# A change to a kernel

A Trainium2 kernel in raw Bass. Each change is traced through the code before it is run; then its result is given, and at the end why.

## The inputs

From the reference program:

~~~python
kernel_name = 'mk_xattn_seq_d2_seqx_r4_8f3493'
~~~

The reference program's inputs, by name, type and shape:

~~~text
x: float32 [2, 1024, 256]
ctx_768: float32 [2, 77, 192]
mask_BxS_bf0: bool [2, 1024]
mask_BxS2_bf0: bool [2, 77]
L0_xattn_ln1_g: float32 [256]
L0_xattn_ln1_b: float32 [256]
L0_xattn_ln2_g: float32 [256]
L0_xattn_ln2_b: float32 [256]
L0_xattn_ln3_g: float32 [256]
L0_xattn_ln3_b: float32 [256]
L0_xattn_sa_wq: float32 [256, 1024]
L0_xattn_sa_wk: float32 [256, 1024]
L0_xattn_sa_wv: float32 [256, 1024]
L0_xattn_sa_wo: float32 [1024, 256]
L0_xattn_sa_bo: float32 [256]
L0_xattn_ca_wq: float32 [256, 1024]
L0_xattn_ca_wk: float32 [192, 1024]
L0_xattn_ca_wv: float32 [192, 1024]
L0_xattn_ca_wo: float32 [1024, 256]
L0_xattn_ca_bo: float32 [256]
L0_xattn_ff_w1: float32 [256, 2048]
L0_xattn_ff_b1: float32 [2048]
L0_xattn_ff_w2: float32 [1024, 256]
L0_xattn_ff_b2: float32 [256]
L1_xattn_ln1_w: float32 [256]
L1_xattn_ln1_b: float32 [256]
L1_xattn_qkv_w: float32 [256, 768]
L1_xattn_qkv_b: float32 [768]
L1_xattn_proj_w: float32 [256, 256]
L1_xattn_proj_b: float32 [256]
L1_xattn_ln2_w: float32 [256]
L1_xattn_ln2_b: float32 [256]
L1_xattn_q_w: float32 [256, 256]
L1_xattn_q_b: float32 [256]
L1_xattn_k_w: float32 [192, 256]
L1_xattn_k_b: float32 [256]
L1_xattn_v_w: float32 [192, 256]
L1_xattn_v_b: float32 [256]
L1_xattn_out_w: float32 [256, 256]
L1_xattn_out_b: float32 [256]
L1_xattn_ln3_w: float32 [256]
L1_xattn_ln3_b: float32 [256]
L1_xattn_mlp1_w: float32 [256, 1024]
L1_xattn_mlp1_b: float32 [1024]
L1_xattn_mlp2_w: float32 [1024, 256]
L1_xattn_mlp2_b: float32 [256]
~~~

## The kernel

This version passes the check below. Parts that the changes do not touch are left out, as marked.

~~~python
from contextlib import ExitStack
import concourse.bass as bass
from concourse import mybir
F32 = mybir.dt.float32
F32R = mybir.dt.float32r
BF16 = mybir.dt.bfloat16
U8 = mybir.dt.uint8
ALU = mybir.AluOpType
ACT = mybir.ActivationFunctionType
AX = mybir.AxisListType
P = 128
B, T, D = 2, 1024, 256
TC, DC = 77, 192
NT = B * T
# ... lines 15 to 17 left out
HEADS = 16
# ... lines 19 to 22 left out
HALF = 512
# ... lines 24 to 26 left out
    for dst, src, sem in prefetch:
# ... lines 28 to 39 left out
    def __init__(self, sem, n=0):
        self.sem, self.n = sem, n
# ... lines 42 to 46 left out
def thin_attention(nc, name, ctx, hT, ident, key_low, causal_rows, w):
    G, dh, SLOT = 4, 16, 64
# ... lines 49 to 51 left out
    PAIRS = G // 2
# ... lines 53 to 55 left out
    NBANK = 3
# ... lines 57 to 76 left out
    assert len(set(maxima)) == PAIRS * len(top)
# ... lines 78 to 96 left out
    def width(item):
        return 2 if item[0] == "m" else 1
    def places():
# ... lines 100 to 103 left out
        for i, item in order:
            for k in range(width(item)):
                slot[i, item, k] = len(slot)
        return slot
    PLACE = places()
    def filled(i, item, k=0):
        return PLACE[i, item, k] + 1
    def unit(i, s):
        return i * NB + s
# ... lines 113 to 118 left out
    q_top, k_top = [right(n, [P, B, PAIRS, T], F32R) for n in ("q_top", "k_top")]
# ... lines 120 to 124 left out
    m_parts = right("m_parts", [P, G, QT])
    m_turned = right("m_turned", [G * QT, P], F32R)
    den = right("den", [P, 2, 32])
    recip = right("recip", [P, T])
    rows = recip[:, 0:2 * P].rearrange("p (s n) -> p s n", s=2)
    den_out = nc.dram_tensor(f"{name}_den_out", (NI, G, T), F32).ap()
    front_ps = []
    qk_in, v_in, rows_in = sem("qk_in"), sem("v_in"), sem("rows_in")
    low_in = [sem(f"low_in{b}") for b in range(B)]
    row_in = sem("row_in")
    cleared = sem("cleared")
    zeroed, emptied = sem("zeroed"), sem("emptied")
    front_full = sem("front_full")
    hi_done = sem("hi_done")
    drained = sem("drained")
    top_in = [sem(f"top_in{b}") for b in range(B)]
    stack_in = [sem(f"stack_in{b}") for b in range(B)]
    max_in = sem("max_in")
    joined = sem("joined")
    parted = sem("parted")
    score_full = sem("score_full")
    exp_done = sem("exp_done")
    selected = sem("selected")
    pv_done = sem("pv_done")
    out_taken = sem("out_taken")
    den_in = sem("den_in")
    inverted = sem("inverted")
    den_stored = sem("den_stored")
    recip_in = sem("recip_in")
    scaled = sem("scaled")
    NTOP, NSTACK, NMAX = 2 * G, 6 * G, G
    def head(j):
        return j // 2, SLOT * (j % 2)
    def sync_early(sp):
        with nc.allow_non_contiguous_dma("columns of groups of heads"):
            for kd in range(KD):
                for s in range(2):
                    sp.dma_start(wqk[:, kd, :, s, :], w["qkv"][:, kd, s * D:(s + 1) * D].rearrange(
                        "p (g n) -> p g n", g=NG)).then_inc(qk_in, DMA)
            for s in range(2):
                sp.dma_start(bqk[s * 64:s * 64 + 64, :], w["bias"][s * D:(s + 1) * D, :].rearrange(
                    "(g n) o -> n (g o)", g=NG)).then_inc(qk_in, DMA)
            for u in range(2):
                sp.dma_start(rows[u * SLOT:(u + 1) * SLOT], causal_rows).then_inc(rows_in, DMA)
            sp.dma_start(wv[:], w["qkv"][:, :, 2 * D:3 * D]).then_inc(v_in, DMA)
            sp.dma_start(bv[:], w["bias_row"][:, 2 * D:3 * D].to_broadcast((P, D))).then_inc(v_in, DMA)
            def load_keys(b):
                sp.wait_ge(cleared, b + 1)
                for base in (0, SLOT):
                    sp.dma_start(k_top[base + KEY:base + KEY + 1, b, :, :].bitcast(F32),
# ... lines 175 to 189 stand in the diff
                pe.wait_ge(qk_in, DMA * 6)
            at = b * T + item[1] * PW
            for kd in range(KD):
                mm = pe.matmul(fr[:, 0:PW], wqk[:, kd, g].rearrange("p s n -> p (s n)"), hT[:, kd, at:at + PW],
                               start=(kd == 0), stop=(kd == KD - 1))
        elif kind == "v":
            if item[1] == 0:
                pe.wait_ge(v_in, DMA * 2)
            for t in range(2):
                at = (item[1] * 2 + t) * P
                for kd in range(KD):
                    mm = pe.matmul(fr[:, t * D:(t + 1) * D], hT[:, kd, at:at + P], wv[:, kd, :],
                                   start=(kd == 0), stop=(kd == KD - 1))
        elif kind == "m":
            _, r, f = item
            if item == maxima[0]:
# ... lines 206 to 212 stand in the diff
                split = n - P if k0 + n == (qt + 1) * P else n
                for lo_k, hi_k, rows_of in ((0, split, CAUSAL), (split, n, KD_ROWS)):
                    if lo_k == hi_k:
                        continue
                    for u in range(2):
                        base = SLOT * u
                        mm = pe.matmul(bank(i, item, u)[:, c0 + lo_k:c0 + hi_k],
                                       q_top[base:base + rows_of, b, r, at],
                                       k_top[base:base + rows_of, b, r, k0 + lo_k:k0 + hi_k],
                                       start=True, stop=True, skip_group_check=True)
                        if u == 0 and n_seg == len(top[f]) - 1 and hi_k == n:
                            mm.then_inc(front_full, 1)
                c0 += n
        else:
            pe.wait_ge(parted, 2 * (i + 1))
            mm = pe.transpose(fr[0:G * QT, 0:P], m_parts[:].rearrange("p g t -> p (g t)"), ident[:])
        mm.then_inc(front_full, 1)
    def high(act, i, item):
        if item[0] != "p":
            return
        g, b = divmod(i, B)
        if i >= 2:
            act.wait_ge(stack_in[b], DMA * NSTACK * (i // B))
            act.wait_ge(top_in[b], DMA * NTOP * (i // B))
        act.wait_ge(front_full, filled(i, item))
        at = slice(item[1] * PW, (item[1] + 1) * PW)
        nc.scalar.activation(hi[:, b, at], front_ps[PLACE[i, item, 0] % NBANK][:, 0:PW], ACT.Identity,
                             bias=bqk[:, g:g + 1]).then_inc(hi_done, 1)
    def clear(act, b):
        for dst, n in ((q_top, 0), (k_top, 1)):
            ins = nc.scalar.activation(
                dst[:, b].rearrange("p r (t n) -> p (r t) n", n=P),
                rows[:, n, :].unsqueeze(1).to_broadcast((P, PAIRS * KT, P)), ACT.Identity)
        ins.then_inc(cleared, 1)
    def drain(dve, i, item):
        kind = item[0]
        g, b = divmod(i, B)
        fr = [front_ps[PLACE[i, item, k] % NBANK] for k in range(width(item))]
        if kind == "p":
            at = slice(item[1] * PW, (item[1] + 1) * PW)
            dve.wait_ge(hi_done, NPROJ * i + item[1] + 1)
            dve.scalar_tensor_tensor(out=lo[:, b, at], in0=fr[0][:, 0:PW], scalar=bqk[:, g:g + 1],
                                     in1=hi[:, b, at].bitcast(F32), op0=ALU.add, op1=ALU.subtract).then_inc(drained, 1)
        elif kind == "v":
            if item[1] == 0:
                dve.wait_ge(v_in, DMA * 2)
                dve.wait_ge(zeroed, 1)
            dve.wait_ge(front_full, filled(i, item))
            vb, t = divmod(item[1] * 2, KT)
            dst = v_buf[:, vb, t:t + 2, 0:HEADS * VW].rearrange("p t (j d) -> p t j d", d=VW)[:, :, :, 0:dh]
            bias = bv[:].rearrange("p (j d) -> p j d", d=dh).unsqueeze(1).to_broadcast((P, 2, HEADS, dh))
            dve.tensor_tensor(dst, fr[0][:].rearrange("p (t j d) -> p t j d", t=2, d=dh), bias,
                              ALU.add).then_inc(drained, 1)
        elif kind == "m":
# ... lines 267 to 270 left out
            for u in range(2):
                dve.wait_ge(front_full, filled(i, item, u))
                j = 2 * r + u
                if segs == 1:
                    dve.tensor_reduce(mx[:, b, j, place:place + 1], fr[u][:, 0:n], AX.X, ALU.max).then_inc(drained, 1)
                else:
                    dve.tensor_reduce(mx[:, b, j, place:place + 9:8],
                                      fr[u][:, 0:2 * n].rearrange("p (s n) -> p s n", s=2), AX.X,
                                      ALU.max).then_inc(drained, 1)
            if item == LAST_M:
                join(dve, i, b)
        else:
# ... lines 283 to 285 left out
            dve.tensor_copy(m_turned[:], fr[0][0:G * QT, 0:P]).then_inc(drained, 1)
    def join(dve, i, b):
        dve.wait_ge(drained, filled(i, LAST_M, 1))
# ... lines 289 to 297 left out
    def load_top(pool, i):
        b = i % B
        pool.wait_ge(drained, filled(i, ("p", NPROJ - 1)))
# ... lines 301 to 325 left out
    def run(oT, w_out, prefetch):
        with ExitStack() as own:
# ... lines 328 to 331 left out
            q_stack, k_stack = [sb(n, [P, B, PAIRS, T], F32R) for n in ("q_stack", "k_stack")]
            p_buf = sb("p_buf", [P, NPB, G, HALF])
            front_ps[:] = [ps(f"front{i}", [P, HALF]) for i in range(NBANK)]
            score_ps = [ps(f"score{i}", [P, 2, HALF]) for i in range(PAIRS)]
            out_ps = ps("out", [P, HALF])
            with nc.Block() as block:
                @block.sync
                def _(sp):
                    def load_stack(i):
                        b = i % B
                        sp.wait_ge(drained, filled(i, ("p", NPROJ - 1)))
                        if i >= 2:
                            sp.wait_ge(score_full, unit(i - 2, NB) * PAIRS)
# ... lines 345 to 353 left out
                    def load_max(i):
                        b = i % B
                        sp.wait_ge(drained, filled(i, ("t",)))
                        for j in range(G):
                            r, base = head(j)
                            sp.dma_start(q_stack[base + 3 * dh:base + 3 * dh + 1, b, r, :].bitcast(F32),
                                         m_turned[j * QT:(j + 1) * QT, :].bitcast(F32)).then_inc(max_in, DMA)
                    with nc.allow_non_contiguous_dma("columns of groups of heads"):
                        load_stack(0)
                        for base in (0, SLOT):
                            one = base + 3 * dh
                            sp.dma_start(k_stack[one:one + 1].rearrange("p b r t -> p (b r) t").bitcast(F32),
                                         key_low[B:B + 1, :].unsqueeze(1).to_broadcast((1, B * PAIRS, T))).then_inc(row_in, DMA)
                            sp.dma_start(q_stack[one + 1:one + 2].rearrange("p b r t -> p (b r) t").bitcast(F32),
                                         key_low[B:B + 1, :].unsqueeze(1).to_broadcast((1, B * PAIRS, T))).then_inc(row_in, DMA)
                            for b in range(B):
                                sp.dma_start(k_stack[one + 1:one + 2, b, :, :].bitcast(F32),
                                             key_low[b:b + 1, :].unsqueeze(1).to_broadcast((1, PAIRS, T))).then_inc(row_in, DMA)
                        load_max(0)
                        sp.wait_ge(emptied, 1)
                        fetch_early(sp, prefetch)
                        for i in range(NI):
                            if i + 1 < NI:
                                load_stack(i + 1)
                                load_max(i + 1)
                @block.tensor
                def _(pe):
                    def scores(i, s):
                        b = i % B
                        if (i, s) == (0, 0):
                            pe.wait_ge(row_in, DMA * 8)
                        if s == 0:
                            pe.wait_ge(stack_in[b], DMA * NSTACK * (i // B + 1))
                            pe.wait_ge(max_in, DMA * NMAX * (i + 1))
                        for r in range(PAIRS):
                            if unit(i, s) >= 1:
                                pe.wait_ge(exp_done, (unit(i, s) - 1) * PAIRS + r + 1)
                            c0 = 0
                            for kt, q0, n in bins[s]:
                                for u in range(2):
                                    base = SLOT * u
                                    mm = pe.matmul(score_ps[r][:, u, c0:c0 + n], k_stack[base:base + KS, b, r, kt * P:(kt + 1) * P],
                                                   q_stack[base:base + KS, b, r, q0:q0 + n], start=True, stop=True,
                                                   skip_group_check=True)
                                c0 += n
                            mm.then_inc(score_full, 1)
                    def weighted(i, s):
                        g, b = divmod(i, B)
                        h = 0 if s < LOWER else 1
                        if s in (0, LOWER) and (i, h) != (0, 0):
# ... lines 404 to 412 stand in the diff
                                at = VW * (G * g + j)
                                mm = pe.matmul(out_ps[32 * j:32 * j + 32, q0 - h * HALF:q0 - h * HALF + n], v_buf[:, b, kt, at:at + 32],
                                               p_buf[:, unit(i, s) % NPB, j, c0:c0 + n], start=(s in (0, LOWER)),
                                               stop=(s in (LOWER - 1, NB - 1)), skip_group_check=True)
                            c0 += n
                        mm.then_inc(pv_done, 1)
                    for i, item in late:
                        made(pe, i, item)
                    for i in range(NI):
                        for s in range(NB):
                            todo = [(i + ahead, item) for ahead, item in lanes[s] if i + ahead < NI]
                            firsts = [e for e in todo if e[1][0] == "m"][:1]
                            scores(i, s)
                            for e in firsts:
                                made(pe, *e)
                            if s >= 1:
                                weighted(i, s - 1)
                            elif i >= 1:
                                weighted(i - 1, NB - 1)
                            for e in todo:
                                if e not in firsts:
                                    made(pe, *e)
                    weighted(NI - 1, NB - 1)
                @block.scalar
                def _(act):
                    def exponent(i, s, r):
                        n = unit(i, s)
                        act.wait_ge(score_full, n * PAIRS + r + 1)
                        if n >= NPB:
                            act.wait_ge(pv_done, n - NPB + 1)
                        cols = sum(seg[2] for seg in bins[s])
                        nc.scalar.activation(p_buf[:, n % NPB, 2 * r:2 * r + 2, 0:cols], score_ps[r][:, :, 0:cols], ACT.Exp,
                                             scale=SCALE).then_inc(exp_done, 1)
                    def take(i, h):
                        g, b = divmod(i, B)
                        act.wait_ge(pv_done, unit(i, (LOWER, NB)[h]))
                        at = slice(b * T + h * HALF, b * T + (h + 1) * HALF)
                        nc.scalar.activation(oT[:, g, at], out_ps[:], ACT.Identity).then_inc(out_taken, 1)
                    for i in range(NI):
                        for s in range(NB):
                            for r in range(PAIRS):
                                exponent(i, s, r)
                            if s == 0 and i >= 1:
                                take(i - 1, 1)
                            if s == LOWER:
                                take(i, 0)
                            for ahead, item in lanes[s]:
                                if i + ahead < NI:
                                    high(act, i + ahead, item)
                    take(NI - 1, 1)
# ... lines 463 to 474 left out
                def _(pool):
# ... lines 476 to 479 left out
                    for i in range(NI):
                        for s in range(NB):
                            if on_diagonal[s]:
                                n = unit(i, s)
                                for r in range(PAIRS):
                                    pool.wait_ge(exp_done, n * PAIRS + r + 1)
# ... lines 486 to 504 left out
        for i, item in early[slot]:
# ... lines 506 to 514 left out
        for i, item in early[slot]:
# ... lines 516 to 519 left out
        for i, item in early[slot]:
# ... lines 521 to 541 left out
    return Beside(front_ps, NBANK, sync=sync_early, tensor=tensor_early, scalar=scalar_early, vector=vector_early,
                  gpsimd=gpsimd_early), run, finish
def wide_attention(nc, name, hT, ident, ones, w, oT, spare):
    G, dh = 2, 64
# ... lines 546 to 548 left out
    STEPS = HALVES * KT
    UNITS = STEPS // 2
    NPB = 4
    NBANK = 3
# ... lines 553 to 583 left out
    items = {item for u in range(UNITS) for _, item in lanes[u]}
    assert items - {("den", 0), ("den", 1)} == set(first_front) | {item for u in range(UNITS) for who, item in lanes_first[u]
# ... lines 586 to 588 left out
    def places():
        body, n = {}, 0
        for u in range(UNITS):
# ... lines 592 to 596 left out
        for i in range(2 * NG):
            table = lanes_of(*divmod(i, B))
            order += [(i + OFFSET[who], item) for u in range(UNITS) for who, item in table[u]
                      if 0 <= i + OFFSET[who] < 2 * NG]
        order.append((2 * NG - 1, ("den", 1)))
        filled, drained, taken, free, last = {}, {}, {}, {}, {}
        for i, item in order:
            for k in range(2 if item[0] == "m" else 1):
                bank = body[item, k] % NBANK
                free[i, item, k] = last.get(bank, (None, 0))
                filled[i, item, k] = len(filled) + 1
                to = taken if item[0] == "den" else drained
                to[i, item, k] = len(to) + 1
                last[bank] = ("den" if item[0] == "den" else "front", to[i, item, k])
        return n, body, filled, drained, taken, free
    NSLOT, BODY, FILLED, DRAINED, TAKEN, FREE = places()
    NDRAIN = NSLOT - HALVES
    assert NSLOT % NBANK == 0
# ... lines 615 to 618 left out
    def filled_count(g, b, item, k=0):
# ... lines 620 to 622 left out
    def drained_count(g, b, item, k=0):
# ... lines 624 to 626 left out
    def bank(item, k=0):
        return BODY[item, k] % NBANK
# ... lines 629 to 658 left out
    with ExitStack() as ctx:
# ... lines 660 to 679 left out
        front_ps = [ps(f"front{i}", [P, HALF]) for i in range(NBANK)]
# ... lines 681 to 688 left out
        drained = sem("drained")
# ... lines 690 to 692 left out
        exp_done = sem("exp_done")
# ... lines 694 to 708 left out
        with nc.Block() as block:
            @block.sync
            def _(sp):
# ... lines 712 to 716 left out
                def maxima(g, b, h):
                    if is_first(g, b) and h == 0:
                        sp.wait_ge(cleared, 1)
                    sp.wait_ge(drained, drained_count(g, b, ("t", h)))
# ... lines 721 to 727 left out
                def both(g, b):
# ... lines 729 to 736 left out
                    if b2 == 1 and not is_last(g2, b2):
                        sp.wait_ge(drained, drained_count(g2, b2, ("v", 1)))
# ... lines 739 to 743 left out
            def _(pe):
                def wait_free(g, b, item, *made_of):
# ... lines 746 to 753 left out
                    if counts:
                        pe.wait_ge(drained, max(counts) if isinstance(g, int) else shifted(max(counts), g, NDRAIN))
# ... lines 756 to 812 left out
                def scores(g, b, s):
                    h, kt = divmod(s, KT)
                    if s == 0:
                        if is_first(g, b):
                            pe.wait_ge(ones_set, 2)
                            pe.wait_ge(drained, drained_count(g, b, ("q", 1)))
                    if kt == 0:
                        pe.wait_ge(max_in, lin(g, b, DMA * NMAX * HALVES, DMA * NMAX * (h + 1)))
                    if s * G >= NSCORE:
                        pe.wait_ge(exp_done, lin(g, b, TILES, s * G - NSCORE + G))
                    elif not is_first(g, b):
                        pe.wait_ge(exp_done, lin(g, b, TILES, s * G - NSCORE + G))
# ... lines 825 to 834 left out
                def weighted(g, b, s):
                    h, kt = divmod(s, KT)
                    if kt == 0:
                        if s == 0:
                            pe.wait_ge(drained, drained_count(g, b, ("v", 1)))
                        if not (is_first(g, b) and h == 0):
                            pe.wait_ge(out_taken, lin(g, b, HALVES, h))
                    pe.wait_ge(exp_done, lin(g, b, TILES, (s + 1) * G))
# ... lines 843 to 849 left out
                def both(g, b):
                    for u in range(UNITS):
# ... lines 852 to 875 left out
            def _(act):
# ... lines 877 to 887 left out
                def exponent(g, b, s):
# ... lines 889 to 891 left out
                    for j in range(G):
                        n = s * G + j
                        act.wait_ge(score_full, lin(g, b, TILES, n + 1))
                        nc.scalar.activation(p_buf[:, s % NPB, j, :], score_ps[n % NSCORE][:], ACT.Exp,
                                             scale=SCALE).then_inc(exp_done, 1)
# ... lines 897 to 920 left out
                def both(g, b):
                    for u in range(UNITS):
                        if u == 1 and not is_first(g, b):
                            take(*before(g, b), 1)
                        if u == UNITS // 2 + 1:
# ... lines 926 to 933 left out
                        if u == UNITS - 2 and splits(g, b):
# ... lines 935 to 940 left out
            def _(dve):
# ... lines 942 to 945 left out
                def low(g, b, item):
# ... lines 947 to 950 left out
                    dve.tensor_tensor(lo[:, b, at], front_ps[bank(item)][:], hi[:, b, at].bitcast(F32),
                                      ALU.subtract).then_inc(drained, 1)
                def front_item(g, b, item):
# ... lines 954 to 957 left out
                    elif kind == "v":
                        dve.wait_ge(front_full, filled_count(g, b, item))
                        dve.tensor_copy(v_buf[:, b, item[1] * 4:item[1] * 4 + 4, :],
                                        fr[:].rearrange("p (t d) -> p t d", t=4)).then_inc(drained, 1)
                    elif kind == "m":
                        _, qt, half = item
                        for j in range(G):
                            dve.wait_ge(front_full, filled_count(g, b, item, j))
                            dve.tensor_reduce(mx[:, b, j, qt, half:half + 1], front_ps[bank(item, j)][:], AX.X,
                                              ALU.max).then_inc(drained, 1)
                        if item[1:] in ((QH - 1, 1), (QT - 1, 1)):
                            join(g, b, qt // QH, drained_count(g, b, item, 1))
                    else:
# ... lines 971 to 976 left out
                        dve.scalar_tensor_tensor(out=m_turned[:, 1, :], in0=rows, scalar=-1.0,
                                                 in1=m_turned[:, 0, :].bitcast(F32), op0=ALU.mult,
                                                 op1=ALU.subtract).then_inc(drained, 1)
                def join(g, b, h, count):
                    if not (is_first(g, b) and h == 0):
                        dve.wait_ge(front_full, filled_count(*((g, b, ("t", 0)) if h else (*before(g, b), ("t", 1)))))
                    dve.wait_ge(drained, count)
# ... lines 984 to 994 left out
                def both(g, b):
                    for u in range(UNITS):
# ... lines 997 to 1011 left out
            def _(pool):
# ... lines 1013 to 1022 left out
                for c in range(HALVES, CHUNKS):
                    pool.wait_ge(h_high, c + 1)
                    nc.gpsimd.tensor_tensor(h_lo[:, :, tokens(c)], hT[:, :, tokens(c)], h_hi[:, :, tokens(c)].bitcast(F32),
                                            ALU.subtract).then_inc(h_low_late, 1)
                def both(g, b):
                    for s in range(STEPS):
                        h, kt = divmod(s, KT)
                        if kt == 0:
                            if not is_first(g, b):
                                normalise(*before(g, b), h)
                            continue
                        pool.wait_ge(exp_done, lin(g, b, TILES, (s + 1) * G))
                        cur = p_buf[:, s % NPB]
                        if kt == 1:
                            if not is_first(g, b):
                                pool.wait_ge(front_full, filled_count(*before(g, b), ("den", h)))
                            prev = p_buf[:, (s - 1) % NPB]
                        else:
                            pool.wait_ge(added, lin(g, b, NADD, sums(s) - 1))
                            prev = acc[:, h]
                        nc.gpsimd.tensor_tensor(acc[:, h], prev, cur, ALU.add).then_inc(added, 1)
                        if s == STEPS - 3 and splits(g, b):
                            split_w(g + 1)
                    if is_last(g, b):
                        normalise(g, b, 0)
                        normalise(g, b, 1)
                walk(pool, nothing, both)
def cross_attention(nc, name, cfg, hT, ctxT, ident, kv, w, oT, prefetch=()):
    dh, biased = cfg["dh"], cfg["biased"]
    wide = dh == 64
    HR = P // dh
    QG = HEADS // HR
    PAIRS, CH = HEADS // 2, NT // HALF
    VW = 64 if wide else 32
    UNITS = PAIRS * CH
    PQ = 1 if wide else HR // 2
    TQ = HALF // P
    U = 2 * TQ
    SCALE = float(dh) ** -0.5
    DA = HEADS * dh
    VC = min(DA, HALF)
    NV = B * DA // VC
    NS = 4
    KVB = 3
    O_LAG, T_LAG, D_LAG, C_LAG = (2, 1, 1, 3) if wide else (3, 2, 2, 4)
    def pair(n):
        return n // CH if wide else n % PAIRS
    def chunk(n):
        return n % CH if wide else n // PAIRS
    def batch(n):
# ... lines 1073 to 1080 stand in the diff
        def ps(n, shape):
            return ctx.enter_context(nc.psum_tensor(f"{name}_{n}", shape, F32))
        def sem(n):
            return ctx.enter_context(nc.semaphore(f"{name}_{n}"))
        wk, wv, wq, bk, bv, bq = (kv.get(n) for n in ("wk", "wv", "wq", "bk", "bv", "bq"))
        w_in, w_count = kv["sem"], kv["count"]
        keys = sb("keys", [P, QG, HR, B, TC])
        v_all = sb("v_all", [P, PAIRS, B, 2, VW])
        k_sb = sb("k_sb", [P, 2, B, TC])
        own = sb("own", [P, HR])
        q_sb = sb("q_sb", [P, 2, HALF])
        s_sb = sb("s_sb", [P, NS, U, TC])
        top = sb("top", [P, 2, U])
        total = sb("total", [P, 2, U])
        inv = sb("inv", [P, 2, U])
        probs = sb("probs", [P, 2, U, P])
        turned = sb("turned", [P, 2, 2, HALF])
        q_ps = ps("q_ps", [P, HALF])
        s_ps = [ps(f"s_ps{i}", [P, 2, HALF]) for i in range(2)]
        t_ps = ps("t_ps", [P, 2, HALF])
        o_ps = ps("o_ps", [P, HALF])
        kv_bank = [t_ps[:, 0, :], t_ps[:, 1, :], o_ps[:]]
        made, cleared, zeroed = sem("made"), sem("cleared"), sem("zeroed")
        k_full, k_out, k_set = sem("k_full"), sem("k_out"), sem("k_set")
        v_full, v_set = sem("v_full"), sem("v_set")
        q_full, q_done = sem("q_full"), sem("q_done")
        s_full, s_taken = sem("s_full"), sem("s_taken")
        topped, shifted = sem("topped"), sem("shifted")
        exp_done = sem("exp_done")
        total_done, inv_done = sem("total_done"), sem("inv_done")
        scaled = sem("scaled")
        t_full, t_done = sem("t_full"), sem("t_done")
        o_full, o_done = sem("o_full"), sem("o_done")
        def scores(n):
            return s_ps[n % 2][:, :, 0:TQ * TC].rearrange("p h (u k) -> p h u k", u=TQ)
        def split(ap):
            return ap.rearrange("p (h u) k -> p h u k", h=2)
        def per_unit(ap):
            return ap.rearrange("p (h u) -> p h u", h=2).unsqueeze(3).to_broadcast((P, 2, TQ, TC))
        def slots(step):
            for n in range(UNITS + C_LAG):
                step(n)
        def unit(n):
            return 0 <= n < UNITS
        with nc.Block() as block:
            @block.sync
            def _(sp):
                with nc.allow_non_contiguous_dma("small vectors"):
                    fetch_early(sp, prefetch)
            @block.tensor
            def _(pe):
                def bank_free(m):
                    m -= KVB
                    if 0 <= m < QG:
                        pe.wait_ge(k_out, m + 1)
                    elif m >= QG:
                        pe.wait_ge(v_set, m - QG + 1)
                def keys_of(g):
                    bank_free(g)
                    for k in range(KC):
                        mm = pe.matmul(kv_bank[g % KVB][:, 0:B * TC].rearrange("p (b t) -> p b t", b=B),
                                       wk[0:CW, k, g * P:(g + 1) * P], ctxT[0:CW, :, k, 0:TC],
                                       start=(k == 0), stop=(k == KC - 1))
                    mm.then_inc(k_full, 1)
                def values_of(i):
                    b, c = i % B, i // B
                    bank_free(QG + i)
                    for k in range(KC):
                        mm = pe.matmul(kv_bank[(QG + i) % KVB][0:TC, 0:VC], ctxT[0:CW, b, k, 0:TC],
                                       wv[0:CW, k, c * VC:(c + 1) * VC], start=(k == 0), stop=(k == KC - 1))
                    mm.then_inc(v_full, 1)
# ... lines 1152 to 1159 stand in the diff
                                       start=(k == 0), stop=(k == KD - 1))
                    mm.then_inc(q_full, 1)
# ... lines 1162 to 1173 stand in the diff
                    mm.then_inc(s_full, 1)
                def weighted(n):
# ... lines 1176 to 1184 stand in the diff
                                       turned[:, n % 2, j, :], start=True, stop=True, skip_group_check=True)
                    mm.then_inc(o_full, 1)
                def turn(n):
# ... lines 1188 to 1196 stand in the diff
                            mm = pe.transpose(t_ps[:, j, t * P:(t + 1) * P], probs[:, n % 2, 2 * t + j, :], ident[:])
                    mm.then_inc(t_full, 1)
                pe.wait_ge(w_in, DMA * w_count)
                keys_of(0)
                query(0)
                keys_of(1)
                score(0)
                for g in range(2, QG):
                    keys_of(g)
                for i in range(NV):
                    values_of(i)
                def slot(n):
                    if n:
                        score(n)
                    query(n + 1)
                    weighted(n - O_LAG)
                    turn(n - T_LAG)
                slots(slot)
            @block.scalar
            def _(act):
                def keys_of(g):
                    act.wait_ge(k_full, g + 1)
                    if g >= 2:
                        act.wait_ge(k_set, B * (g - 1))
                    nc.scalar.activation(k_sb[:, g % 2], kv_bank[g % KVB][:, 0:B * TC].rearrange("p (b t) -> p b t", b=B),
                                         ACT.Identity, bias=bk[:, g:g + 1] if biased else 0.0).then_inc(k_out, 1)
                def query(n):
                    if not unit(n) or n % PQ:
                        return
                    i = n // PQ
                    act.wait_ge(q_full, i + 1)
                    if i >= 2:
                        act.wait_ge(s_full, PQ * (i - 1))
                    nc.scalar.activation(q_sb[:, i % 2, :], q_ps[:], ACT.Identity,
                                         bias=bq[:, group(n):group(n) + 1] if biased else 0.0).then_inc(q_done, 1)
                def exponent(n):
                    if not unit(n):
                        return
                    act.wait_ge(shifted if biased else s_taken, n + 1)
                    e = s_sb[:, n % NS]
                    nc.scalar.activation(e, e, ACT.Exp, scale=SCALE).then_inc(exp_done, 1)
                def evict(n):
                    if not unit(n):
                        return
                    act.wait_ge(t_full, n + 1)
                    if n >= 2:
                        act.wait_ge(o_full, n - 1)
                    nc.scalar.activation(turned[:, n % 2], t_ps[:], ACT.Identity).then_inc(t_done, 1)
                if biased:
                    act.wait_ge(w_in, DMA * w_count)
# ... lines 1247 to 1261 left out
            def _(dve):
                def keys_of(g):
                    dve.wait_ge(k_out, g + 1)
                    for b in range(B):
                        dve.tensor_tensor(keys[:, g, :, b, :], k_sb[:, g % 2, b, :].unsqueeze(1).to_broadcast((P, HR, TC)),
                                          own[:].unsqueeze(2).to_broadcast((P, HR, TC)), ALU.mult).then_inc(k_set, 1)
                def values_of(i):
                    b, c = i % B, i // B
                    n_pairs = VC // dh // 2
                    dve.wait_ge(v_full, i + 1)
                    src = kv_bank[(QG + i) % KVB][0:TC, 0:VC].rearrange("p (r j d) -> p r j d", r=n_pairs, j=2)
                    dst = v_all[0:TC, c * n_pairs:(c + 1) * n_pairs, b, :, 0:dh]
                    if biased:
                        bias = bv[0:TC, :].rearrange("p (r j d) -> p r j d", r=n_pairs, j=2)
                        dve.tensor_tensor(dst, src, bias, ALU.add).then_inc(v_set, 1)
                    else:
                        dve.tensor_copy(dst, src).then_inc(v_set, 1)
                def take(n):
                    if not unit(n):
# ... lines 1281 to 1283 left out
                    if biased:
                        if n >= NS:
                            dve.wait_ge(scaled, n - NS + 1)
                        mask = w["key_low"](batch(n)).unsqueeze(1).unsqueeze(1).to_broadcast((P, 2, TQ, TC))
                        dve.tensor_tensor(dst, scores(n), mask, ALU.add).then_inc(s_taken, 1)
                        dve.wait_ge(s_taken, n + 1)
# ... lines 1290 to 1292 left out
                    else:
                        if n >= 2:
                            dve.wait_ge(s_taken, n - 1)
# ... lines 1296 to 1300 left out
                        dve.tensor_tensor(dst, scores(n), per_unit(top[:, n % 2, :]), ALU.subtract).then_inc(s_taken, 1)
                def invert(n):
                    if not unit(n):
                        return
                    u = n % 2
                    dve.wait_ge(exp_done, n + 1)
# ... lines 1307 to 1313 left out
                def copy(n):
                    if not unit(n):
# ... lines 1316 to 1318 left out
                    if wide:
                        dve.tensor_copy(oT[:, pair(n), at], o_ps[:]).then_inc(o_done, 1)
                    else:
                        r = slice(64 * (pair(n) % 2), 64 * (pair(n) % 2) + 64)
                        dve.tensor_copy(oT[r, pair(n) // 2, at], o_ps[r, :]).then_inc(o_done, 1)
# ... lines 1324 to 1347 left out
            def _(pool):
# ... lines 1349 to 1358 left out
                def shift(n):
                    if not biased or not unit(n):
# ... lines 1361 to 1365 left out
                def scale(n):
                    if not unit(n):
# ... lines 1368 to 1383 left out
class Shared:
    def __init__(self, sem):
        self.sem, self.base = sem, 0
    def since(self, value):
        return self.base + value
    def advance(self, by):
        self.base += by
NORM_SEMS = ("loaded", "x_ready", "prod_full", "summed", "stat", "var_done", "sd_done", "normed", "turn_full",
             "h_done", "stored")
def project_norm(nc, shared, name, src, wts, loads, early, x, ln, hT, ident, out, prefetch=(), x_in=None, x_src=None,
# ... lines 1394 to 1401 left out
    with ExitStack() as ctx:
# ... lines 1403 to 1426 left out
        h_done = shared["h_done"]
        stored = shared["stored"]
        def chunk(i):
            first, size = groups[i]
            return (first + size - 1) // XCHUNK
        with nc.Block() as block:
            @block.sync
            def _(sp):
                with nc.allow_non_contiguous_dma("small vectors"):
                    fetch_early(sp, w_loads)
                    if not early:
                        fetch_early(sp, loads)
                    if x_src is not None:
                        fetch_early(sp, x_loads(x, x_src, x_in))
                    fetch_early(sp, prefetch)
                beside.sync(sp)
                if out is not None:
                    for i, (first, size) in enumerate(groups):
                        tiles = slice(first, first + size)
                        sp.wait_ge(summed.sem, summed.since(i + 1))
                        sp.dma_start(out[:, tiles, :], x[:, tiles, :]).then_inc(stored.sem, DMA)
                    sp.wait_ge(stored.sem, stored.since(NG * DMA))
            @block.gpsimd
            def _(pool):
                if KN:
                    pool.wait_ge(loaded.sem, loaded.since(DMA * len(loads)))
                    for c in range(TT // XCHUNK):
                        tiles = slice(c * XCHUNK, (c + 1) * XCHUNK)
                        if x_in is not None:
                            pool.wait_ge(x_in[c].sem, x_in[c].since(DMA))
                        nc.gpsimd.tensor_tensor(x[:, tiles, :], x[:, tiles, :],
                                                bias_b[:].unsqueeze(1).to_broadcast((P, XCHUNK, D)),
                                                ALU.add).then_inc(x_ready.sem, 1)
                        beside.gpsimd(pool, c)
            @block.tensor
            def _(pe):
                def product(i):
                    first, size = groups[i]
                    if i == 0 and w_in is None:
                        pe.wait_ge(loaded.sem, loaded.since(DMA * len(loads)))
                    if i >= NPROD:
                        pe.wait_ge(summed.sem, summed.since(i - NPROD + 1))
                    for t in range(size):
                        at = (first + t) * P
                        for k in range(KN):
                            if w_in is not None and (i, t) == (0, 0) and k % (KN // 2) == 0:
                                pe.wait_ge(w_in[k // (KN // 2)], DMA)
                            mm = pe.matmul(prod[i % NPROD][:, t, :], src[:, k, at:at + P], wt[:, k, :],
                                           start=(k == 0), stop=(k == KN - 1))
                    mm.then_inc(prod_full.sem, 1)
# ... lines 1477 to 1484 stand in the diff
                                              hn[:, i % 2, t, k * P:(k + 1) * P], ident[:])
                    mm.then_inc(turn_full.sem, 1)
                def ready(i):
                    pe.wait_ge(h_done.sem, h_done.since(i + 1))
                for i in range(NG):
                    if KN:
                        beside.source(pe, groups[i][0])
                        product(i)
                    if ln and i >= 1:
                        turn(i - 1)
                    beside.tensor(pe, i, ready)
                if ln:
                    turn(NG - 1)
                    beside.tensor(pe, NG, ready)
            @block.vector
            def _(dve):
                step = Step(stat.sem, stat.base)
                def stats_of(i):
                    first, size = groups[i]
                    tiles = slice(first, first + size)
                    u = i % 2
                    if KN:
                        dve.wait_ge(x_ready.sem, x_ready.since(chunk(i) + 1))
                        dve.wait_ge(prod_full.sem, prod_full.since(i + 1))
                        dve.tensor_tensor(x[:, tiles, :], prod[i % NPROD][:, 0:size, :], x[:, tiles, :],
                                          ALU.add).then_inc(summed.sem, 1)
                        dve.wait_ge(summed.sem, summed.since(i + 1))
                    elif first % XCHUNK == 0:
                        dve.wait_ge(x_in[chunk(i)].sem, x_in[chunk(i)].since(DMA))
                    if not ln:
                        return
                    for t in range(size):
                        ins = dve.bn_stats(stats[:, u, t, :], x[:, first + t, :])
                    step(ins)
                    step.wait(dve)
                    for t in range(size):
                        ins = dve.bn_aggr(mv[:, u, t, :], stats[:, u, t, :])
                    step(ins)
                    step.wait(dve)
                    dve.tensor_scalar(ve[:, u, 0:size], mv[:, u, 0:size, 1], EPS, None, ALU.add).then_inc(var_done.sem, 1)
                def normalise(i):
                    first, size = groups[i]
                    u = i % 2
                    dve.wait_ge(sd_done.sem, sd_done.since(i + 1))
                    step(dve.reciprocal(rs[:, u, 0:size], sd[:, u, 0:size]))
                    step.wait(dve)
                    if i >= 2:
                        dve.wait_ge(turn_full.sem, turn_full.since(i - 1))
                    for t in range(size):
                        ins = dve.tensor_scalar(hn[:, u, t, :], x[:, first + t, :], mv[:, u, t, 0:1],
# ... lines 1535 to 1544 left out
            def _(act):
                def root(i):
                    size = groups[i][1]
                    act.wait_ge(var_done.sem, var_done.since(i + 1))
                    nc.scalar.activation(sd[:, i % 2, 0:size], ve[:, i % 2, 0:size], ACT.Sqrt).then_inc(sd_done.sem, 1)
                def evacuate(i):
                    first, size = groups[i]
                    if i == 0:
                        act.wait_ge(loaded.sem, loaded.since(DMA * len(loads)))
                    act.wait_ge(turn_full.sem, turn_full.since(i + 1))
# ... lines 1555 to 1558 left out
                    ins.then_inc(h_done.sem, 1)
# ... lines 1560 to 1575 left out
        if ln:
            for s in (var_done, sd_done, normed, turn_full, h_done):
# ... lines 1578 to 1581 left out
def hidden_layer(nc, name, hT, w1, b1, gated, hid, prefetch=()):
# ... lines 1583 to 1585 left out
    with ExitStack() as ctx:
# ... lines 1587 to 1604 left out
        last = done if gated else gelu
# ... lines 1606 to 1618 left out
        with nc.Block() as block:
            @block.sync
            def _(sp):
# ... lines 1622 to 1631 left out
                with sp.Fori(1, MT // 2, 1) as i:
                    for u in range(2):
                        sp.wait_ge(last, i * (2 * NC4) + (u - 1) * NC4)
# ... lines 1635 to 1888 left out
~~~

## The check

Each version is built for the chip and then run in the instruction-level simulator with its race detector on. The run must end, and the outputs must be finite and agree with the reference within bounds. A version can fail by a data race, a semaphore race, a deadlock, NaN or inf, wrong values, a read of memory that it has not written, or a refusal by the build. The simulator fills memory that was never written with NaN and refuses most reads of bytes that still belong to an earlier tile.

## Change 1, to the kernel above

~~~diff
--- before.py
+++ after.py
@@ -175,15 +175,17 @@
                                  key_low[b:b + 1, :].unsqueeze(1).to_broadcast((1, PAIRS, T))).then_inc(low_in[b], DMA)
             load_keys(0)
             load_keys(1)
-    def wait_bank(pe, i, item, k):
-        if PLACE[i, item, k] >= NBANK:
-            pe.wait_ge(drained, PLACE[i, item, k] - NBANK + 1)
+    def wait_bank(pe, i, item):
+        last = PLACE[i, item, width(item) - 1]
+        if last >= NBANK:
+            pe.wait_ge(drained, last - NBANK + 1)
     def bank(i, item, k=0):
         return front_ps[PLACE[i, item, k] % NBANK]
     def made(pe, i, item):
         kind = item[0]
         g, b = divmod(i, B)
-        wait_bank(pe, i, item, 0)
+        if item[0] != "t":
+            wait_bank(pe, i, item)
         fr = bank(i, item)
         if kind == "p":
             if (i, item) == (0, ("p", 0)):
@@ -206,7 +208,6 @@
                 if i < B:
                     pe.wait_ge(low_in[b], DMA * 2)
                 pe.wait_ge(top_in[b], DMA * NTOP * (i // B + 1))
-            wait_bank(pe, i, item, 1)
             c0 = 0
             for n_seg, (qt, k0, n) in enumerate(top[f]):
                 at = slice(qt * P, (qt + 1) * P)
@@ -404,9 +405,10 @@
                             pe.wait_ge(out_taken, 2 * i + h)
                         if (i, s) == (0, 0):
                             pe.wait_ge(drained, filled(0, ("v", 7)))
-                        pe.wait_ge(exp_done, (unit(i, s) + 1) * PAIRS)
                         if on_diagonal[s]:
                             pe.wait_ge(selected, diagonals(i, s) * PAIRS)
+                        else:
+                            pe.wait_ge(exp_done, (unit(i, s) + 1) * PAIRS)
                         c0 = 0
                         for kt, q0, n in bins[s]:
                             for j in range(G):
@@ -1073,8 +1075,6 @@
         return chunk(n) * HALF // T
     def group(n):
         return pair(n) * 2 // HR
-    def v_needed(n):
-        return pair(n) * 2 * dh // VC * B + batch(n) + 1
     with ExitStack() as ctx:
         def sb(n, shape, dt=F32):
             return ctx.enter_context(nc.sbuf_tensor(f"{name}_{n}", shape, dt))
@@ -1152,8 +1152,6 @@
                 def query(n):
                     if not unit(n) or n % PQ:
                         return
-                    if n:
-                        pe.wait_ge(q_done, n // PQ)
                     r0 = group(n) * P
                     for k in range(KD):
                         mm = pe.matmul(q_ps[:], wq[:, k, r0:r0 + P], hT[:, k, chunk(n) * HALF:(chunk(n) + 1) * HALF],
@@ -1162,12 +1160,14 @@
                 def score(n):
                     if not unit(n):
                         return
-                    pe.wait_ge(q_done, n // PQ + 1)
-                    pe.wait_ge(k_set, B * (group(n) + 1))
-                    if n >= 2:
-                        pe.wait_ge(s_taken, n - 1)
+                    if n % PQ == 0:
+                        pe.wait_ge(q_done, n // PQ + 1)
+                    if n == 0:
+                        pe.wait_ge(k_set, B)
                     g, j = group(n), pair(n) * 2 % HR
                     for t in range(TQ):
+                        if t == TQ - 1 and n > O_LAG:
+                            pe.wait_ge(o_done, n - O_LAG)
                         mm = pe.matmul(scores(n)[:, t // 2, 2 * (t % 2):2 * (t % 2) + 2, :],
                                        q_sb[:, n // PQ % 2, t * P:(t + 1) * P], keys[:, g, j:j + 2, batch(n), :],
                                        start=True, stop=True)
@@ -1176,9 +1176,8 @@
                     if not unit(n):
                         return
                     pe.wait_ge(t_done, n + 1)
-                    if n >= 1:
+                    if n >= UNITS - O_LAG:
                         pe.wait_ge(o_done, n)
-                    pe.wait_ge(v_set, v_needed(n))
                     r0 = 0 if wide else 64 * (pair(n) % 2)
                     for j in range(2):
                         mm = pe.matmul(o_ps[r0 + VW * j:r0 + VW * j + VW, :], v_all[:, pair(n), batch(n), j, :],
@@ -1188,9 +1187,7 @@
                     if not unit(n):
                         return
                     pe.wait_ge(scaled, n + 1)
-                    if n >= 1:
-                        pe.wait_ge(t_done, n)
-                    else:
+                    if n == 0:
                         pe.wait_ge(v_set, NV)
                     for j in range(2):
                         for t in range(TQ):
@@ -1477,8 +1474,6 @@
                 def turn(i):
                     first, size = groups[i]
                     pe.wait_ge(normed.sem, normed.since(i + 1))
-                    if i >= 2:
-                        pe.wait_ge(h_done.sem, h_done.since(i - 1))
                     for k in range(KD):
                         for t in range(size):
                             mm = pe.transpose(turned[i % 2][:, k, t * P:(t + 1) * P],
~~~

### Trace

1. Hunks in diff order.
 - Thin `wait_bank`: one wait on `drained` for an item's last slot; skipped for `t` items (banks `front_ps`).
 - `made`, `m` branch: the second `wait_bank` goes.
 - Thin `weighted`: on a diagonal unit only `selected` is waited, otherwise `exp_done` (`p_buf`).
 - `cross_attention`: `v_needed` goes.
 - `query`: the `q_done` wait goes (`q_ps`).
 - `score`: `q_done` only at `n % PQ == 0`; `k_set` only at n = 0; the `s_taken` wait goes (`s_ps`); `o_done` is waited before the last t.
 - Cross `weighted`: `o_done` only for the last O_LAG units; `v_set` wait goes (`o_ps`, `v_all`).
 - Cross `turn`: the `t_done` wait goes (`t_ps`).
 - `project_norm` `turn`: the `h_done` wait goes (`turned`).

2. Thin `wait_bank`. For an `m` item in slots p and p+1 with NBANK = 3, the old waits were drained >= p-2 and then drained >= p-1. The new one is drained >= p-1 at the start, which is stronger. Can it deadlock? It asks for drains of slots up to p-2, all before this item. It closes for `m`, `p` and `v`.
 For `t`, the remaining wait is `pe.wait_ge(parted, 2 * (i + 1))`. `join` begins with `dve.wait_ge(drained, filled(i, LAST_M, 1))`, so if `parted` follows from the join, every slot through LAST_M is drained. That covers the bank if `t` lies at most three slots after LAST_M's second slot. The order and the producer of `parted` are in left-out lines, so this stays undecided.

3. Thin `weighted`. Does `selected` imply the exponents? The pool runs `pool.wait_ge(exp_done, n * PAIRS + r + 1)` for every r of a diagonal unit, with PAIRS = 2. At r = 1 it needs exp_done >= 2n+2, exactly the removed `(unit(i, s) + 1) * PAIRS`. The increment of `selected` and `diagonals` are left out; the count is the one already used. With one increment per pair the full count implies both exponents.

4. Cross `query`. Is `q_ps` free? In the wide form PQ = 1: slot n runs `score(n)`, which waits q_done >= n+1, then `query(n + 1)`, whose old wait was n+1. Equal. In the narrow form dh is below 64; dh = 16, the value in `thin_attention`, gives HR = 8 and PQ = 4. `query(4)` runs in slot 3 and needs q_done >= 1, already met by `score(0)`. `query(8)` in slot 7 needs 2, met by `score(4)`. Closed by `if n % PQ == 0: pe.wait_ge(q_done, n // PQ + 1)`.

5. `k_set` and `v_set`. `turn(0)` still waits `v_set` >= NV. It is in slot 1 (wide) or slot 2 (narrow). `weighted(0)` is in slot 2 or 3, later, so `v_all` is covered. Group 1 is first read by `score(4)` in either form, after `turn(0)`. If VectorE writes all keys before its last value, its strict FIFO, as the Trainium skill states in its PSUM page, puts those keys behind NV. The calling order is left out. Before slot 0 only group 0 is read, under `pe.wait_ge(k_set, B)`.

6. `o_ps` and `t_ps`. For weighted(m), the old wait is o_done >= m. Slot m+O_LAG first runs score(m+O_LAG), which waits o_done >= m when m >= 1 and the unit exists. Units beyond that are m >= UNITS-O_LAG, which keep their own wait. Closed. For turn(m), the same slot first runs weighted(m-1) because O_LAG - T_LAG = 1 in both forms, and that waits t_done >= m. Closed by `pe.wait_ge(t_done, n + 1)`.

7. `s_ps`. `scores(n)` is `s_ps[n % 2]`, so score(n) overwrites what take(n-2) reads; the removed wait was s_taken >= n-1. What orders it now?
 Wide form, O_LAG, T_LAG = 2, 1. Slot n-1 ends with turn(n-2), which waits scaled >= n-1. Scaling unit n-2 follows its exponent, and `exponent` waits `shifted` or `s_taken` for it, so the read is done. For n = 2, slot 1 runs turn(0) with scaled >= 1. This closes given that the scaling follows the exponent.

8. Narrow form, O_LAG, T_LAG = 3, 2, with PQ = 4. PE runs:
 - before the slots: `score(0)` writes `s_ps[0]` after q_done >= 1 and k_set >= 2; then keys and values. With QG = 2, NV = 2, `bank_free(2)` waits nothing and `bank_free(3)` waits only k_out >= 1, a ScalarE count.
 - slot 0: query(1) returns; weighted(-3) and turn(-2) return.
 - slot 1: `score(1)` writes `s_ps[1]`; query(2) returns; weighted(-2) and turn(-1) return.
 - slot 2: `score(2)` writes `s_ps[0]` again. 2 % 4 is not 0, n is not 0, and `n > O_LAG` is 2 > 3, false. No wait at all.
 turn(0), with its `scaled` wait, comes after score(2) in that slot, too late.
 The reader of `s_ps[0]` is VectorE in take(0): `dve.tensor_tensor(dst, scores(n), mask, ALU.add)` if biased, otherwise the subtraction of the maximum. Either increments `s_taken` on completion, and no PE wait on `s_taken` remains. Could k_set >= 2 cover it? It is met before score(0) has filled the bank, so it cannot.

9. Does a later unit recover? For n = 5, slot 4 ended with turn(2), scaled >= 3, so units 0 to 2 are taken, but unit 3 holds `s_ps[1]`. The new wait is o_done >= 2, only before t = 3; tiles t = 0, 1, 2 are already written, and it covers only units 0 and 1. The read of take(3) is unordered. At n = 31, turn(28) covers units through 28, while unit 29 is needed. So the gap recurs wherever q_done does not happen to help.
 The Trainium skill's PSUM page says that engines are not arbitrated on a bank and quadrant: a TensorE write beside a VectorE access collides.

10. Is the narrow form used? The calls are left out. The printed code carries `wide = dh == 64` with a full narrow set of lags, and attention layers of both widths (`dh = 16` and `dh = 64`), so both forms are very likely run.

11. `project_norm` `turn`. turned[i % 2] is reused two groups later. `normed` follows `sd_done`, from ScalarE's root(i); if that engine evacuates i-2 before root(i), the order holds. The loop order is left out, as is what `beside.tensor` does with `ready`. Undecided.

12. Weighing: most removals close on other waits, and the two in steps 2 and 11 rest on unseen order. The narrow `score(2)` writing `s_ps[0]` with nothing ordering it after take(0) is present on every schedule once that form runs. Wrong scores could follow too, but the unordered PSUM write and read is met first. The forecast is a data race on `s_ps`.

Verdict before the run: it fails with a data race (chance of passing: 8 in 100).

### Result

The version failed with a data race.

~~~text
PsumBankConflict: PSUM bank conflict (core 0): DVE READ(ca1_s_ps0) and the earlier PE WRITE(ca1_s_ps0) both use PSUM bank 1, partitions 0-31, and nothing orders them: the earlier instruction is PE instruction #6808 and engine DVE is only synchronized with PE instructions through #6798.
Prior Instruction I-13051 :  PE Matmult out=[dt.float32@ca1_s_ps0_set+154:[[1024, 128], [1, 154]]] in=[dt.float32@ca1_keys_set+616:[[2464, 128], [154, 2], [1, 77]], dt.float32@ca1_q_sb_set+128:[[1024, 128], [1, 128]]] start_tensor_calc=True stop_tensor_calc=True tile_size=(128, 128) tile_position=(0, 0) 
Current Instruction I-13805 : DVE TensorTensor wait:S[ca1_s_full]>=1 out=[dt.float32@ca1_s_sb_set:[[2464, 128], [1, 616]]] in=[dt.float32@ca1_s_ps0_set:[[1024, 128], [512, 2], [1, 308]], dt.float32@ctx_low_set:[[154, 128], [0, 2], [0, 4], [1, 77]]] op=AluOpType.add  update:S[ca1_s_taken]++1
~~~

## Trying a fix

Step 8 found it: `keys` offset 616 is 4 * 154, so pair 2, and +154 with `q_sb` +128 is t = 1 of `score(2)`. DVE's wait `s_full` >= 1 and update `s_taken` are take(0). PE #6808 lies past #6798; narrow slots need the `s_taken` wait.

~~~diff
--- before.py
+++ after.py
@@ -1165,4 +1165,6 @@
                     if n == 0:
                         pe.wait_ge(k_set, B)
+                    if n >= 2 and not wide:
+                        pe.wait_ge(s_taken, n - 1)
                     g, j = group(n), pair(n) * 2 % HR
                     for t in range(TQ):
~~~

In the narrow form every score from n = 2 now waits for take(n-2), the last reader of its bank, before its first matmul; the wide form keeps the order through `scaled`. The count is the original one, so this wait adds no cycle. The hidden risk is `o_done` inside `score`: if VectorE calls `take(n)` before `copy(n - C_LAG)`, both sides wait for each other. That order is left out, though C_LAG = O_LAG + 1 makes copy first likely. Chance of passing: 66 in 100.

The patched version passed the check.

The pass confirms that take(0) was the missing order, and shows no deadlock from the `o_done` wait inside `score`; the run was not on a chip. It cures the fault and gives up only the narrow form's removal of the `s_taken` wait. The cause's "narrow slots need" that wait is proven for n = 2 alone: from n = 3 the earlier `turn(n - 3)` likely orders the read already. Copy first in VectorE's slot was a guess at left-out lines.

## Why change 1 failed

The deciding rule is that nothing arbitrates two engines on one PSUM bank and quadrant, as the Trainium skill's PSUM page states, so software must order them. Before the change `pe.wait_ge(s_taken, n - 1)` did so for each reuse of `s_ps[n % 2]`. A chip could be harmed by a collision or by overwritten scores (not run).

The trace in hindsight. Step 8 decided it. Its "then keys and values" is not exact: with QG = 2 the loop `for g in range(2, QG)` is empty, so only values follow `score(0)`; nothing rests on it. The message's offsets also fit narrow unit 10 and wide unit 8, but those come after `turn(0)`, whose `scaled` wait likely follows take(0). That leaves unit 2 and settles step 10's guess that the narrow form runs.

Step 9 is likely false in its main claim. "The read of take(3) is unordered" overlooks VectorE's own lag: `invert(2)` falls in its slot 3, likely after `take(3)` of the same slot, so `scaled` >= 3 covers unit 3. Likewise `turn(28)` likely covers unit 29 too, so "the gap recurs" would fail. "Covers only units 0 and 1" has the same flaw: `copy(1)`, with C_LAG = 4, falls in slot 5. Those loops are left out, and the patched version waits from n = 2 on, so its pass does not test this.

Steps 2 and 11, and in part steps 3, 5 and the wide form in step 7, rested on left-out lines; the patched version keeps those edits and passed, which settles them for the checker only.

To carry over. When a buffer-reuse wait is dropped because a lagged wait in the same loop implies it, run the first slots by hand: until the lagged stage has run once, the reuse is unprotected unless another wait orders it. Before extending the fault to later slots, add the consumer engine's own lag.
